# A change to a kernel

A Trainium2 kernel in Tile. Each change is traced through the code before it is run; then its result is given, and at the end why.

## The inputs

From the reference program:

~~~python
kernel_name = 'mk_macaron_d2_jaxref_r8_47e290'
~~~

The reference program's inputs, by name, type and shape:

~~~text
L0_attn_x: float32 [2, 1024, 128]
L0_attn_W_qkv: float32 [384, 128]
L0_attn_b_qkv: float32 [384]
L0_ffn_Win: float32 [128, 64]
L0_ffn_bin_: float32 [64]
L0_ffn_W1: float32 [64, 16]
L0_ffn_b1: float32 [64, 16]
L0_ffn_W2: float32 [64, 16]
L0_ffn_b2: float32 [64]
L0_ffn_Wout: float32 [64, 128]
L0_ffn_bout: float32 [128]
L1_attn_Wi_f: float32 [772, 128]
L1_attn_conv_w_f: float32 [512, 1, 4]
L1_attn_conv_b_f: float32 [512]
L1_attn_dt_bias_f: float32 [4]
L1_attn_A_log_f: float32 [4]
L1_attn_D_f: float32 [4]
L1_attn_norm_w_f: float32 [256]
L1_attn_Wo_f: float32 [128, 256]
L1_attn_Wi_b: float32 [772, 128]
L1_attn_conv_w_b: float32 [512, 1, 4]
L1_attn_conv_b_b: float32 [512]
L1_attn_dt_bias_b: float32 [4]
L1_attn_A_log_b: float32 [4]
L1_attn_D_b: float32 [4]
L1_attn_norm_w_b: float32 [256]
L1_attn_Wo_b: float32 [128, 256]
L1_ffn_gate_w: float32 [8, 128]
L1_ffn_w1: float32 [8, 128, 448]
L1_ffn_w2: float32 [8, 448, 128]
L1_ffn_w3: float32 [8, 128, 448]
~~~

## The kernel

This version passes the check below. Parts that the changes do not touch are left out, as marked.

~~~python
import math
from contextlib import ExitStack
from functools import partial
from itertools import chain
import numpy as np
import concourse.bass as bass
import concourse.tile as tile
from concourse import mybir
F32 = mybir.dt.float32
F32R = mybir.dt.float32r
I32 = mybir.dt.int32
AF = mybir.ActivationFunctionType
ALU = mybir.AluOpType
AX = mybir.AxisListType
PSUM = bass.MemoryType.PSUM
DRAM = bass.MemoryType.DRAM
B, T, D = 2, 1024, 128
NB = T // 128
E, CAP = 8, 320
NSLOT = E * CAP
FBS = (128, 128, 128, 64)
YB = 107
HOT = (6, 7)
WARM = 0
LOP = "PP"
KSE = "VAPP"
CHAIN = 3
NACT = 6
JORD = (4, 0, 5, 1, 6, 2, 7, 3)
EPS = 1e-5
SCALE = 1.0 / math.sqrt(8.0)
BOUND = 40.0
LG = "11"
YF = "00"
YA = "22"
HP = "00"
AHEAD, CVP, LB, LC = 1, 1, 4, 6
TICKS = 2
PRE1 = 16
BUFS = dict(**{"as": 1}, raw=2, yg=3, rd=3, L=2, cth=1, xdt=2, xde=2, zs=2, ym=3, H=2, yT=2, xb=2, Gm=2, avs=1, o=2, mxq=1, sh=1, shh=1, shl=1)
SLOTS = (dict(xT="0", xn="1", cc="23"), dict(xT="4", xn="5", cc="68", r="68", sg="9", P="012374"))
E0 = dict(M="012345")
G1 = dict(A="6", B="7")
E1 = dict(M=("234567", "234567", "23567"))
L0 = dict(C="0", Q="1", T="1", R="2", Z="2", Y="3")
L1 = dict(C="4", Q="5", T="5", R="6", Z="6", Y="7")
H0 = dict(A="1")
H1 = dict(A="5")
P1 = dict(A="7")
F0 = dict(M="0123456")
F1 = dict(M=("01234567", "01234567", "01234567", "012345"), O="67")
def _bc(ap, shape):
    return ap.broadcast_to(shape)
class Net:
    def __init__(self, ctx, tc, I, out, stages=6):
        self.tc, self.nc, self.I, self.out, self.stages = tc, tc.nc, I, out, stages
        ec = ctx.enter_context
        pool = lambda st, name, **k: st.enter_context(tc.tile_pool(name=name, bufs=1, reuse_waits="tile", **k))
        self.cst = ec(tc.tile_pool(name="cst", bufs=1))
        self.sm = ec(tc.tile_pool(name="sm", bufs=2))
        self.dr = ec(tc.tile_pool(name="dr", bufs=1, space=DRAM))
        self.wp = pool(ctx, "wp")
        k4 = pool(ctx, "k4")
        A = ExitStack()
        self.big = pool(A, "att")
        with ExitStack() as S:
            self.ps, self.k4 = pool(S, "psA", space=PSUM), pool(S, "k4A")
            self.phase((dict(t="0123456789abc"),) * 2, False, A="012", B="34567")
            self.setup()
            self.run(self.ffn0(0, weights=self.ffnw))
# ... lines 71 to 73 left out
            else:
                self.run(self.ffn0(1))
        self.k4 = k4
        if stages > 1:
            self.md = self.big2 = pool(A, "att2")
            with ExitStack() as S:
                self.ps = pool(S, "psB", space=PSUM)
                self.phase((dict(t="0123456"),) * 2, True, A="0", B="0")
                self.prep(0, 0)
                self.guard(0)
# ... lines 84 to 88 left out
        P = ExitStack()
        self.ps = pool(P, "psC", space=PSUM)
        self.phase(SLOTS, False)
        self.big, self.mw, self.md = pool(ctx, "rest"), pool(ctx, "mw"), pool(ctx, "mdB")
        if stages > 3:
            self.moew()
# ... lines 95 to 109 left out
        elif stages > 3:
            self.go(0, {}, self.gather(0))
            self.go(1, E1, chain(self.moe(1), self.gather(1)))
        for b, f in enumerate((F0, F1)):
            if stages > 5:
                self.go(b, f, self.moe(b, HOT if b else ()))
# ... lines 116 to 119 left out
    def go(self, b, banks, gen):
        self.banks[b] = banks
        for _ in gen:
            pass
    def store(self, b):
        for i in range(NB):
            self.nc.sync.dma_start(self.out[b, i * 128 : (i + 1) * 128, :], self.x[b][:, i, :])
            yield 0.2
    def early(self):
        if self.stages > 2:
            yield from self.ffn0(0, self.moe_pre if self.stages > 3 else None)
    def phase(self, slots, shadow, **banks):
        self.slots, self.shadow, self.banks, self.turn = slots, shadow, [banks, banks, {}, {}], {}
        self.wide = slots is SLOTS
        self.lnact = False
    @staticmethod
    def run(gen):
        for _ in gen:
            pass
    def pt(self, b, role, shape, name):
        q = self.banks[b].get(role) or self.banks[b]["M"]
        if not isinstance(q, str):
            q = q[min(self.step // 2, len(q) - 1)]
        k = self.turn[q] = self.turn.get(q, -1) + 1
        return self.ps.tile(shape, F32, name=name, tag="p" + q[k % len(q)], bufs=1)
    def t4(self, b, shape, name, role="t", dt=F32):
        q = self.slots[b].get(role) or self.slots[b]["t"]
        k = self.turn["s" + q] = self.turn.get("s" + q, -1) + 1
        c = q[k % len(q)]
        return (self.md if c in "789" and self.wide else self.k4).tile(shape, dt, name=name, tag="s" + c, bufs=1)
    def t1(self, b, shape, name, tag, dt=F32):
        return self.md.tile(shape, dt, name=name, tag=f"{tag}{b}", bufs=BUFS[tag])
    def ts(self, shape, name, b=0, dt=F32):
        n = math.prod(shape[1:])
        tag, bufs = ("ts1", 8) if n == 1 else ("ts16", 10) if n <= 16 else ("ts", 12)
        return self.sm.tile(shape, dt, name=name, tag=f"{tag}{b}", bufs=bufs)
    def ctile(self, name, shape, dt=F32):
        return self.cst.tile(shape, dt, name=name, tag=name)
    def cload(self, name, q=None, pool=None):
        ap = self.I[name]
        t = (pool or self.cst).tile(list(ap.shape), F32, name="c_" + name, tag="c_" + name)
        (q or self.nc.sync).dma_start(t, ap)
        return t
    def setup(self):
        nc, I = self.nc, self.I
        self.x, self.rt, self.lnout, self.lnh, self.ms, self.xc, self.cnt, self.sc, self.hot = [], {}, {}, {}, {}, {}, {}, {}, {}
        for b in range(B):
            self.x.append(self.ctile(f"x{b}", [128, NB, D]))
        self.loadx(0)
        self.fpk = self.wp.tile([128, 4, D], F32, name="fpk", tag="W2")
        self.win2 = self.fpk[:, 0]
# ... lines 171 to 176 left out
        nc.scalar.dma_start(self.bo, I["bout"])
        self.ident = c[:, 0:128]
        self.Ule = c[:, 128:256]
        self.Lge = c[:, 256:384]
# ... lines 181 to 187 left out
        self.slot = c[:, 756:762].rearrange("p (e j) -> p e j", e=2)
# ... lines 189 to 193 left out
        self.Xd = [self.dr.tile([NSLOT, D], F32, name=f"Xd{b}", tag=f"Xd{b}") for b in range(B)]
        self.vwd = self.dr.tile([len(HOT) * 2 * NB, 128], F32, name="vwd", tag="vwd")
        self.Yd = [self.dr.tile([NSLOT, D], F32, name=f"Yd{b}", tag=f"Yd{b}") for b in range(B)]
        self.gate = self.cload("gate", nc.scalar)
    def loadx(self, b):
        for h in range(2):
            rows = self.I["x"][b, h * 512 : (h + 1) * 512].rearrange("(i p) d -> p i d", p=128)
            self.nc.sync.dma_start(self.x[b][:, h * 4 : h * 4 + 4, :], rows)
    def warm(self):
        nc = self.nc
        z = self.t4(0, [128, 512], "z", dt=mybir.dt.bfloat16)
        nc.vector.memset(z, 0.0)
        for _ in range(WARM):
            nc.tensor.matmul(self.pt(0, "B", [128, 512], "pw"), z[:, 0:128], z, start=True, stop=True)
    def ffnw(self):
# ... lines 209 to 213 left out
        self.V = self.wp.tile([128, 8, D], F32, name="V", tag="W4")
        for j in range(8 - CHAIN):
            nc.gpsimd.tensor_scalar(self.V[:, j, :], wo2, self.w2c[:, j : j + 1], 0.5, ALU.mult, ALU.mult)
        pr = self.ctile("ffnpr", [128, 8])
        nc.vector.tensor_mul(pr, self.w2c, self.b1c)
# ... lines 219 to 229 left out
    def clear(self):
        nc = self.nc
        zz = self.t4(0, [128, 1024], "zz")
        nc.gpsimd.memset(zz, 0.0)
        for b in range(B):
            v = self.Xd[b].rearrange("(p r) d -> p (r d)", p=128)
            for s in range(0, 2560, 512):
                nc.sync.dma_start(v[:, s : s + 512], zz[:, 0:512])
            yield 1.0
    def mambaw(self):
        nc, I = self.nc, self.I
        self.wz = self.wp.tile([128, 512], F32, name="wz", tag="W2")
        nc.sync.dma_start(self.wz, I["wz"])
        nc.gpsimd.tensor_scalar(self.wz, self.wz, 0.5, 0.0, ALU.mult, ALU.add)
        self.wx = self.wp.tile([128, 2, 4, 128], F32, name="wx", tag="W4")
        nc.sync.dma_start(self.wx, I["wx"])
        self.wdt = self.cload("wdt", nc.sync, self.mw)
        mc = self.cload("mconv", nc.sync, self.mw)
        nc.vector.tensor_scalar(mc, mc, 0.5, None, ALU.mult)
        self.convw = mc[:, :, :, 0:4]
        self.convb = mc[:, :, :, 4:5]
        nw = self.cload("normw", nc.sync, self.mw)
        self.wo = self.cload("wo", nc.sync, self.mw)
        for d in range(2):
            for k in range(2):
                nc.vector.tensor_scalar(self.wo[:, d, k, :], self.wo[:, d, k, :], nw[:, d, k : k + 1], None, ALU.mult)
        hb = self.mw.tile([128, 2, 8], F32, name="hb", tag="hb")
        nc.sync.dma_start(hb, I["headp"].partition_broadcast(128))
        self.dtb = hb[:, 0, :]
        self.Abc = self.mw.tile([128, 8], F32, name="Abc", tag="Abc")
# ... lines 260 to 262 left out
        self.Dg = self.mw.tile([128, 4, 128], F32, name="Dg", tag="Dg")
# ... lines 264 to 267 left out
    def ln(self, b, h, half=False):
        nc = self.nc
        x = self.x[b]
        if self.lnh.get(b) is None:
            small = lambda name, w, n: self.sm.tile([128, NB] + w, F32, name=name, tag=f"{name}{b}", bufs=n)
# ... lines 273 to 279 left out
        xn, xT = self.lnout[b]
# ... lines 281 to 293 left out
        pt = self.pt(b, "A", [128, 512], "pt")
# ... lines 295 to 301 left out
        yield 1.0
    def proj(self, b, w, xT, n):
        ps = self.pt(b, "B", [128, 512], "proj")
        self.nc.tensor.matmul(ps, w, xT[:, n * 512 : (n + 1) * 512], start=True, stop=True)
        return ps
    def ffn0(self, b, then=None, weights=None):
# ... lines 308 to 316 left out
        xn, xT = self.lnout[b]
        x = self.x[b].rearrange("p i d -> p (i d)")
        for n in range(2):
# ... lines 320 to 336 left out
            else:
                nc.scalar.activation(s2, ps, AF.Identity, bias=self.bin2)
                po = self.pt(b, "B", [128, 4, D], "po")
                g, first = None, [True]
                def outs(r, w, last=False):
                    for i in range(4):
                        q = slice(i * 128, (i + 1) * 128)
                        nc.tensor.matmul(po[:, i, :], r[:, q], w, start=first[0], stop=last and i == 3)
                        first[0] = False
# ... lines 346 to 367 left out
    def attw(self):
# ... lines 369 to 371 left out
        self.bv = self.big.tile([128, D], F32, name="bv", tag="bv")
        nc.scalar.dma_start(self.bv, self.I["bv"].partition_broadcast(128))
        self.cs = self.cload("rope", nc.sync, self.big)
        qk = self.big.tile([128, 3, T], F32R, name="qk", tag="qk")
# ... lines 376 to 379 left out
        self.vaug = [self.big.tile([128, NB, 168], F32, name=f"va{b}", tag=f"va{b}") for b in range(B)]
# ... lines 381 to 383 left out
        self.shift = [self.dr.tile([32, T], F32, name=f"shift{b}", tag=f"shift{b}") for b in range(B)]
# ... lines 385 to 388 left out
    def flag(self):
# ... lines 390 to 404 left out
        fl = self.sm.tile([1, 1], I32, name="fl", tag="fl", bufs=1)
        nc.vector.tensor_scalar(fl, bm, (BOUND / (SCALE * (D + 1))) ** 2, None, ALU.is_gt)
        self.rv = nc.values_load(fl[0:1, 0:1], min_val=0, max_val=1)
    def qkv(self, b):
# ... lines 409 to 411 left out
        xn, xT = self.lnout[b]
        hl = [[self.big.tile([128, T], F32R, name="hl", tag="hl", bufs=8) for _ in range(2)] for _ in range(2)]
# ... lines 414 to 428 left out
                sub = nc.gpsimd.tensor_sub if self.shadow or LOP[t] == "P" else nc.vector.tensor_sub
# ... lines 430 to 444 left out
    def guard(self, b):
        nc, tc = self.nc, self.tc
        with tc.If(self.rv > 0):
            if True:
# ... lines 449 to 461 left out
                pm = self.pt(b, "A", [128, 128], "pm")
                nc.tensor.transpose(pm, mxq.rearrange("p h i -> p (h i)"), self.ident)
                sh = self.t1(b, [128, 128], "sh", "sh")
                nc.vector.tensor_scalar(sh, pm, -1.0, None, ALU.mult)
                shh = self.t1(b, [128, 128], "shh", "shh", F32R)
                shl = self.t1(b, [128, 128], "shl", "shl", F32R)
                nc.vector.tensor_copy(shh, sh)
                nc.vector.tensor_sub(shl, sh, shh.bitcast(F32))
                for h in range(16):
                    for t, s in enumerate((shh, shl)):
                        nc.sync.dma_start(
                            self.shift[b][2 * h + t, :].rearrange("(i q) -> i q", q=128),
                            s.bitcast(F32)[h * NB : (h + 1) * NB, :],
                        )
    def prep(self, b, hg):
        nc = self.nc
        qhl, khl = self.split[b]
        qS, kst = self.qS[hg % 2], self.kst
        src = slice(hg * 32, hg * 32 + 32)
        for t, (iq, ik) in enumerate(((0, 0), (0, 1), (1, 0))):
            dst = slice(t * 32, t * 32 + 32)
            nc.sync.dma_start(kst.bitcast(F32)[dst, :], khl[ik][src, :])
            nc.sync.dma_start(qS.bitcast(F32)[dst, :], qhl[iq][src, :])
        kS = self.big2.tile([128, 4, T], F32R, name="kS", tag="kS", bufs=2)
        for h in range(4):
            if (b or hg) or KSE[h] == "P":
                nc.gpsimd.tensor_scalar(kS[:, h, :], kst.bitcast(F32), self.hsel[:, h : h + 1], 1.0, ALU.mult, ALU.mult)
            elif KSE[h] == "A":
                nc.scalar.activation(kS[:, h, :], kst.bitcast(F32), AF.Copy, scale=self.hsel[:, h : h + 1])
            else:
                nc.vector.tensor_scalar(kS[:, h, :], kst.bitcast(F32), self.hsel[:, h : h + 1], None, ALU.mult)
        self.ready = qS, kS
    def shifts(self, b, hg):
        self.nc.sync.dma_start(self.ready[0].bitcast(F32)[96:104, :], self.shift[b][hg * 8 : hg * 8 + 8, :])
        return self.ready
    def attn(self, b, side):
        nc, tc = self.nc, self.tc
        va = self.vaug[b]
        S = {0: self.shifts(b, 0)}
        U = [(hg, n, kb) for hg in range(4) for n in range(2) for kb in range(NB)]
        P, av = {}, {}
        def scores(u):
            hg, n, kb = U[u]
            qS, kS = S[hg]
            P[u] = self.big2.tile([128, 4, 512], F32, name="P", tag="P", bufs=2)
            for pr in range(2):
                sc = self.ps.tile([128, 2, 512], F32, name="sc", tag="p2", bufs=3)
# ... lines 509 to 517 left out
        def values(u):
            hg, n, kb = U[u]
            if kb == 0:
                av[hg, n] = self.ps.tile([128, 512], F32, name="av", tag="av", bufs=1)
            p = P.pop(u)
            for h in range(4):
                c0 = (hg * 4 + h) * 9
                nc.tensor.matmul(
# ... lines 526 to 529 left out
                    stop=(kb == NB - 1),
                    tile_position=(0, h * 32),
                )
            if kb == NB - 1:
                avs = self.t1(b, [128, 512], "avs", "avs")
                nc.vector.tensor_copy(avs, av[hg, n])
                av[hg, n] = avs
        def finish(u):
            hg, n, kb = U[u]
            avs = av.pop((hg, n))
            pT = self.ps.tile([128, 2, 512], F32, name="pT", tag="p2", bufs=3)
            pT = pT[:, 0, :].rearrange("p (j h c) -> p j h c", j=4, h=4)
            for j in range(4):
                nc.tensor.transpose(pT[:, j].rearrange("p h c -> p (h c)"), avs[:, j * 128 : (j + 1) * 128], self.ident)
            rin = self.sm.tile([128, 4, 4, 1], F32, name="rin", tag="rin", bufs=2)
            nc.vector.reciprocal(rin, pT[:, :, :, 8:9])
            o = self.t1(b, [128, 4, 4, 8], "o", "o")
            nc.vector.tensor_tensor(o, pT[:, :, :, 0:8], _bc(rin, [128, 4, 4, 8]), ALU.mult)
            xs = self.x[b][:, n * 4 : n * 4 + 4, hg * 32 : hg * 32 + 32]
            nc.vector.tensor_add(xs, xs, o.rearrange("p j h c -> p j (h c)"))
        p0 = tc.cur_priority
        with tc.manual_schedule(engines={mybir.EngineType.PE, mybir.EngineType.Activation}):
            for u in range(len(U) + 2):
                if u < len(U):
                    hg, n, kb = U[u]
                    if n == 0 and kb == 2 and hg < 3:
                        self.prep(b, hg + 1)
                        S[hg + 1] = self.shifts(b, hg + 1)
                    scores(u)
                if 0 <= u - 1 < len(U):
                    values(u - 1)
                if u >= 2 and U[u - 2][2] == NB - 1:
                    finish(u - 2)
        with tc.high_priority(offset=tc.cur_priority - p0):
            self.run(side)
    def moew(self):
        nc = self.nc
        self.w13h, self.w13l = [], []
        self.w2 = self.big.tile([128, E, 4, D], F32, name="w2", tag="w2")
        nc.sync.dma_start(self.w2[:, :, 0:3, :], self.I["w2a"])
        for q in range(2):
            nc.sync.dma_start(self.w2[64 * q : 64 * q + 64, q::2, 3, :], self.I["w2b"][:, q::2])
        for e in range(E):
            t = self.big.tile([128, 2, 896], F32R, name="w13", tag=f"w13{e}")
            h, l = t[:, 0], t[:, 1]
            for k, c0 in enumerate(range(0, 896, 256)):
                c1 = min(c0 + 256, 896)
                raw = self.t1(1, [128, c1 - c0], "raw", ("xdt", "xde", "zs")[(4 * e + k) % 3])
                nc.sync.dma_start(raw, self.I["w13"][:, e, c0:c1])
                hk, lk = h[:, c0:c1], l[:, c0:c1]
                r0 = 64 * (e % 2)
                halves = ((), (), ((0, 128),), ((r0, r0 + 64),))[k]
                if k == 0:
                    nc.scalar.activation(hk, raw, AF.Copy, scale=0.5)
                    nc.vector.scalar_tensor_tensor(lk, raw, 0.5, hk.bitcast(F32), ALU.mult, ALU.subtract)
                else:
                    for p, q in halves:
                        nc.gpsimd.tensor_scalar(raw[:, p:q], raw[:, p:q], 0.5, 0.0, ALU.mult, ALU.add)
                    nc.scalar.activation(hk, raw, AF.Copy)
                    nc.vector.tensor_sub(lk, raw, hk.bitcast(F32))
            self.w13h.append(h), self.w13l.append(l)
    def route(self, b, h, hot):
        lim = float(hot[0] * CAP if hot else NSLOT)
        nc = self.nc
        xT = self.lnout[b, h]
        sh3 = [128, 4, E]
        pl = self.pt(b, "A", sh3, "pl")
        for i in range(4):
            nc.tensor.matmul(pl[:, i, :], xT[:, i * 128 : (i + 1) * 128], self.gate, start=True, stop=True)
        st = lambda name, shape=sh3, dt=F32: self.ts(shape, name, b, dt)
        mx = st("lmx", [128, 4, 1])
        nc.vector.tensor_reduce(mx, pl, AX.X, ALU.max)
        lg = st("lg")
        nc.vector.tensor_tensor(lg, pl, _bc(mx, sh3), ALU.subtract)
        yield 1.0
        ex = st("ex")
        nc.scalar.activation(ex, lg, AF.Exp)
        sme = st("sme", [128, 4, 1])
        nc.vector.tensor_reduce(sme, ex, AX.X, ALU.add)
        nc.vector.reciprocal(sme, sme)
        p = st("p")
        nc.vector.tensor_tensor(p, ex, _bc(sme, sh3), ALU.mult)
        desc = self.desc.rearrange("p (i e) -> p i e", e=E)
        ohs, ms = [], []
        cur = p
        for k in range(2):
# ... lines 616 to 623 left out
            nc.vector.tensor_tensor(oh, eq, _bc(mm, sh3), ALU.is_equal)
            ohs.append(oh), ms.append(m)
            if k == 0:
                cur = st("p2")
                nc.vector.scalar_tensor_tensor(cur, oh, -2.0, p, ALU.mult, ALU.add)
        small = lambda name, w, dt=F32, n=1: self.sm.tile([128] + w, dt, name=name, tag=f"{name}{b}", bufs=n)
# ... lines 630 to 634 left out
        M = st("M", [128, E, 4])
# ... lines 636 to 640 left out
        pp = self.pt(b, "A", [128, E * 4], "pp")
        nc.tensor.matmul(pp, self.Um1, Mf, start=True, stop=False)
        if h == 1:
            tot = st("tot", [128, E, 4])
            nc.vector.tensor_tensor(tot, inc, _bc(self.cnt[b][:, :, 3:4], [128, E, 4]), ALU.add)
            inc = tot
        nc.tensor.matmul(pp, self.ones, inc.rearrange("p e i -> p (e i)"), start=False, stop=True)
        big = st("big", [128, E * 4])
        nc.vector.tensor_scalar(big, pp, CAP + 0.5, 1e6, ALU.is_gt, ALU.mult)
        v = st("v", [128, E * 4])
        nc.vector.tensor_add(v, pp, self.soff)
        nc.vector.tensor_add(v, v, big)
        yield 1.0
        vv = v.rearrange("p (e i) -> p i e", i=4)
        q = slice(h * 4, h * 4 + 4)
        d = st("d", [128, 2, 4])
        for k in range(2):
# ... lines 658 to 664 left out
        if hot:
            dk, mk = self.hot[b]
            nc.gpsimd.tensor_copy(dk[:, :, q], d)
            for k in range(2):
                nc.gpsimd.tensor_scalar(mk[:, k, q], ms[k].rearrange("p i o -> p (i o)"), 0.5, 0.0, ALU.mult, ALU.add)
            dw = st("dw", [128, 2, 4])
        else:
# ... lines 672 to 677 left out
    def onehot(self, b, hot):
        nc = self.nc
        dk, mk = self.hot[b]
        vw = self.ts([128, len(hot), 2, NB], "vw", b)
        for n, e in enumerate(hot):
            a = self.ts([128, 2, NB], "hota", b)
            nc.vector.tensor_scalar(a, dk, float(e * CAP), None, ALU.is_ge)
            nc.vector.scalar_tensor_tensor(a, dk, float((e + 1) * CAP), a, ALU.is_lt, ALU.mult)
            for c, m in enumerate((dk, mk)):
                t = self.ts([128, 2, NB], "hott", b)
                nc.vector.tensor_mul(t, a, m)
                nc.vector.tensor_add(vw[:, n, c, :], t[:, 0], t[:, 1])
        w = len(hot) * 2 * NB
        pv = self.pt(b, "M", [w, 128], "pvw")
        nc.tensor.transpose(pv, vw.rearrange("p n c i -> p (n c i)"), self.ident)
        row = self.t1(b, [w, 128], "vwT", "yT")
        nc.vector.tensor_copy(row, pv)
        nc.sync.dma_start(self.vwd, row)
        rows = self.vwd.rearrange("(n c h i) t -> n c h (i t)", n=len(hot), c=2, h=2)
        P = self.P = {e: [self.t4(b, [YB, T], "P", "P") for _ in range(3)] for e in hot}
        loads = [(n, h) for n in range(len(hot)) for h in range(2)]
        vu = {}
        def load(n, h):
            vu[n, h] = [self.t1(0, [YB, 512], "vb", tag) for tag in ("rd", "L")]
            for c, t in enumerate(vu[n, h]):
                nc.sync.dma_start(t, rows[n, c, h].partition_broadcast(YB))
        load(*loads[0])
        yield
        for k, (n, h) in enumerate(loads):
            v, u = vu[n, h]
            if k + 1 < len(loads):
                load(*loads[k + 1])
            for j in range(3):
                o = P[hot[n]][j][:, h * 512 : (h + 1) * 512]
                ins = nc.vector.tensor_scalar(o, v, self.slot[:YB, n, j : j + 1], None, ALU.is_equal)
                self.tc.keep_in_program_order(ins)
                nc.gpsimd.tensor_mul(o, o, u)
                yield
    def moe_pre(self, b, h, hot=(), full=False):
        nc, tc = self.nc, self.tc
        yield from self.ln(b, h, not full)
        yield from self.route(b, h, hot)
        xn = self.lnout[b][0]
        ix = self.rt[b][0]
        if h == 0:
            self.sc[b] = []
        for i in range(h * 4, h * 4 + 4):
            for k in range(2):
                ins = nc.gpsimd.indirect_dma_start(
                    out=self.Xd[b],
                    out_offset=bass.IndirectOffsetOnAxis(ap=ix[:, k, i : i + 1], axis=0),
                    in_=xn[:, i, :],
                    in_offset=None,
                    bounds_check=NSLOT - 1,
                    oob_is_err=False,
                )
                for q in self.sc[b]:
                    tc.declare_no_dep(ins.ins, q.ins, reason="the rows of a scatter are disjoint")
                self.sc[b].append(ins)
            yield 2.2
    def moe(self, b, hot=()):
        nc = self.nc
        xs, gs = {}, {}
        def mm(ps, e, c0, n=128):
            w = slice(c0, c0 + n)
            wh, wl, (xh, xl) = self.w13h[e], self.w13l[e], xs[e]
            nc.tensor.matmul(ps, wh[:, w], xh, start=True, stop=False)
            nc.tensor.matmul(ps, wh[:, w], xl, start=False, stop=False)
            nc.tensor.matmul(ps, wl[:, w], xh, start=False, stop=True)
        def gated(th, u, p1, p3):
            nc.scalar.activation(th, p1, AF.Tanh)
            nc.vector.scalar_tensor_tensor(u, th, 1.0, p3, ALU.add, ALU.mult)
            nc.vector.tensor_mul(u, u, p1)
        def block(e, f):
            p1, p3 = self.pt(b, "M", [128, CAP], "ph1"), self.pt(b, "M", [128, CAP], "ph3")
            mm(p1, e, (0, 128, 512)[f])
            mm(p3, e, (256, 384, 640)[f])
            u = self.t1(b, [128, CAP], "u", ("xdt", "xde", "zs")[f])
            gated(self.t1(b, [128, CAP], "th", "ym"), u, p1, p3)
            gs.setdefault(e, []).append(u)
        def tail(e):
            p = self.pt(b, "M", [128, CAP], "pht")
            mm(p, e, 768)
            th = self.t1(b, [128, CAP], "th", "ym")
            if e % 2 == 0:
                gs["t"] = self.t1(b, [128, CAP], "u", "H")
            u = gs["t"]
            gs[e].append(u)
            r, q = slice(64 * (e % 2), 64 * (e % 2) + 64), slice(64 - 64 * (e % 2), 128 - 64 * (e % 2))
            gated(th[r], u[r], p[r], p[q])
        self.step = 0
        self.xload(b, 0, xs)
        side = self.onehot(b, hot) if hot else iter(())
        for e in range(E):
            self.step = e
            block(e, 0)
            if e != 1:
                next(side, None)
            yield 1.4
            if e > 0:
                self.yout(b, e - 1, gs, hot)
            if hot and e == hot[0]:
                yield from self.gather(b)
            if e < E - 1:
                self.xload(b, e + 1, xs)
            yield 2.0
            for f in (1, 2):
                block(e, f)
                if e > 0:
                    next(side, None)
                yield 1.4
            tail(e)
            yield 0.7
        self.yout(b, E - 1, gs, hot)
        if hot:
            for h in range(2):
# ... lines 794 to 796 left out
    def gather(self, b, blocks=range(NB)):
# ... lines 798 to 800 left out
        for i in blocks:
            for k in range(2):
                yg = self.t1(b, [128, D], "yg", "yg")
                nc.gpsimd.indirect_dma_start(
                    out=yg,
                    out_offset=None,
                    in_=Yd,
                    in_offset=bass.IndirectOffsetOnAxis(ap=ixg[:, k, i : i + 1], axis=0),
                    bounds_check=NSLOT - 1,
                    oob_is_err=False,
                )
                xi = self.x[b][:, i, :]
                nc.vector.scalar_tensor_tensor(xi, yg, wk[:, k, i : i + 1], xi, ALU.mult, ALU.add)
            yield 2.2
    def xload(self, b, e, xs):
        nc = self.nc
        Xd = self.Xd[b]
        r0 = e * CAP
        xd = self.t1(b, [YB, 3, D], "xd", "rd")
        nc.sync.dma_start(xd[:, 0:2, :], Xd[r0 : r0 + 2 * YB, :].rearrange("(j p) d -> p j d", p=YB))
        nc.sync.dma_start(xd[:, 2, :], Xd[r0 + CAP - YB : r0 + CAP, :])
        px = self.pt(b, "X", [128, CAP], "px")
        for j in range(3):
            s0 = min(j * YB, CAP - YB)
            nc.tensor.transpose(px[:, s0 : s0 + YB], xd[:, j, :], self.ident[:YB, :YB])
        hl = self.t4(b, [128, 2, CAP], "xhl", "cc", F32R)
        xh, xl = hl[:, 0], hl[:, 1]
        nc.scalar.activation(xh, px, AF.Copy)
        nc.vector.tensor_sub(xl, px, xh.bitcast(F32))
        xs[e] = xh, xl
    def yout(self, b, e, gs, hot=()):
        nc = self.nc
        Yd = self.Yd[b]
        py = self.pt(b, "X", [YB, 3, D], "py")
        for j in range(3):
            s0 = min(j * YB, CAP - YB)
            sl = slice(s0, s0 + YB)
            for f in range(3):
                nc.tensor.matmul(py[:, j, :], gs[e][f][:, sl], self.w2[:, e, f, :], start=(f == 0), stop=False)
            r0 = 64 * (e % 2)
            nc.tensor.matmul(
                py[:, j, :],
                gs[e][3][r0 : r0 + 64, sl],
                self.w2[r0 : r0 + 64, e, 3, :],
                start=False,
                stop=True,
                tile_position=(r0, 0),
            )
        y = self.t1(b, [YB, 3, D], "y", "L")
        nc.scalar.copy(y, py)
        if e in hot:
            if e == hot[0]:
                self.acc = [self.pt(b, "O", [128, 4, D], "acc") for _ in range(2)]
            for h in range(2):
                for i in range(4):
                    for j in range(3):
                        q = h * 512 + i * 128
                        nc.tensor.matmul(
                            self.acc[h][:, i, :],
                            self.P[e][j][:, q : q + 128],
                            y[:, j, :],
                            start=(e == hot[0] and i + j == 0),
                            stop=(e == hot[-1] and i == 3 and j == 2),
                        )
            return
        r0 = e * CAP
        nc.sync.dma_start(Yd[r0 : r0 + 2 * YB, :].rearrange("(j p) d -> p j d", p=YB), y[:, 0:2, :])
        nc.sync.dma_start(Yd[r0 + 2 * YB : r0 + CAP, :], y[3 * YB - CAP :, 2, :])
    def conv(self, d, qt, xT):
        nc = self.nc
        W = T // 4
        cc = self.t4(d, [128, 4, W], "cc", "cc")
        t0 = qt * W
        edge = qt == (0 if d == 0 else 3)
        w0, wn = (t0, W) if edge else (t0 - 3 if d == 0 else t0, W + 3)
        o0 = t0 - w0
        for j in range(4):
            ps = self.pt(2 + d, "C", [128, wn], "pcv")
            nc.tensor.matmul(ps, self.wx[:, d, j, :], xT[:, w0 : w0 + wn], start=True, stop=True)
            c = cc[:, j, :]
            cw = self.convw[:, d, j]
            nc.scalar.activation(c, ps[:, o0 : o0 + W], AF.Identity, bias=self.convb[:, d, j], scale=cw[:, 3:4])
# ... lines 883 to 891 left out
            if j % 2:
                th = self.t1(d, [128, 2, W], "cth", "rd")
                c = cc[:, j - 1 : j + 1, :]
                nc.scalar.activation(th, c, AF.Tanh)
                nc.vector.scalar_tensor_tensor(c, th, 1.0, c, ALU.add, ALU.mult)
        return cc
    def steps(self, b, n):
        nc, sm = self.nc, self.sm
        xT = self.lnout[b][1]
        sh = [128, NB, 8]
        mt = lambda name, shape, dt=F32: sm.tile(shape, dt, name=name, tag=f"{name}{b}", bufs=1)
        if self.ms.get(b) is None:
            self.ms[b] = mt("dt", sh), mt("dA", sh), mt("ee", [128, 3, 2, NB, 4])
        dt, dA, ee = self.ms[b]
        hh = [128, 4, 8]
        k = slice(n * 4, n * 4 + 4)
        pd = self.pt(b, "A", hh, "pd")
        for i in range(4):
            c = n * 4 + i
            nc.tensor.matmul(pd[:, i, :], xT[:, c * 128 : (c + 1) * 128], self.wdt, start=True, stop=True)
        v = self.ts(hh, "dv", b)
        nc.vector.tensor_tensor(v, pd, _bc(self.dtb.unsqueeze(1), hh), ALU.add)
# ... lines 914 to 928 left out
        nc.vector.scalar_tensor_tensor(q, q, 2.0, z, ALU.add, ALU.mult)
        nc.vector.scalar_tensor_tensor(dt[:, k], v, 0.0, q, ALU.max, ALU.add)
        nc.vector.tensor_tensor(dA[:, k], dt[:, k], _bc(self.Abc.unsqueeze(1), hh), ALU.mult)
        yield 4.0
        pc = self.pt(b, "A", [128, 3, 2, 4, 4], "pc")
# ... lines 934 to 940 left out
        for d in range(2):
            nc.vector.tensor_mul(ee[:, 1, d, k], ee[:, 1, d, k], dt[:, k, 4 * d : 4 * d + 4])
        yield 1.0
    def rates(self, d, a, msk):
        four = [128, 4, 128]
        rd = self.t1(d, four, "rd", "rd")
        self.nc.gpsimd.tensor_tensor(rd, _bc(msk.unsqueeze(1), four), _bc(a.unsqueeze(2), four), ALU.mult)
        return rd
    def prelude(self, b):
        self.ms[b] = None
        for h in (1, 0):
            yield from self.gather(b, range(h * 4 + 3, h * 4 - 1, -1))
            yield from self.ln(b, h)
            yield from self.steps(b, h)
    def post(self, b, hot=()):
        for h in range(2):
            yield from self.moe_pre(b, h, hot, True)
    def scan(self, post):
# ... lines 959 to 961 left out
        H = [None, None]
        A, Bs = {}, {}
        def on(flags, d):
            return flags[d] == "1"
        def ch(i, d):
            return i if d == 0 else NB - 1 - i
        def part_a(b, i, d):
# ... lines 969 to 984 left out
            L = self.t1(d, [128, 4, 128], "L", "L")
# ... lines 986 to 1048 left out
        def part_c(b, i, d):
            ci = ch(i, d)
            yf, rs = Bs.pop((b, i, d))
            pT = self.pt(2 + d, "T", [128, 3, 128], "pTm")
            for j in range(2):
                nc.tensor.transpose(pT[:, j, :], yf[:, j * 128 : (j + 1) * 128], self.ident)
            yT = self.t1(d, [128, 2, 128], "yT", "yT")
            nc.scalar.copy(yT, pT[:, 0:2, :])
            for j in range(2):
                nc.tensor.matmul(pT[:, 2, :], yT[:, j, :], self.wo[:, d, j, :], start=(j == 0), stop=(j == 1))
            xi = self.x[b][:, ci, :]
            nc.vector.scalar_tensor_tensor(xi, pT[:, 2, :], rs, xi, ALU.mult, ALU.add)
        S = [(b, i, d) for b in range(B) for i in range(NB) for d in (1, 0)]
        def cv(k):
            if k < len(S):
                b, i, d = S[k]
                q = ch(i, d) // 2
                xc[b, d, q] = self.conv(d, q, self.lnout[b][1])
        sides = [self.prelude(1)]
        def tick():
            for _ in range(TICKS):
                if sides and next(sides[0], None) is None:
                    sides.pop(0)
        for k in range(0, 4 * AHEAD, 4):
            cv(k)
            cv(k + 1)
        for k in range(len(S) + LC):
# ... lines 1076 to 1079 left out
            if 0 <= k - LC:
                part_c(*S[k - LC])
                if k - LC == len(S) // 2 - 1 and post:
                    sides.append(self.post(0))
                    self.banks[0] = H0
            if 0 <= k - LB < len(S):
# ... lines 1086 to 1094 left out
def _consts():
    f = np.float32
    i = np.arange(128)
    k, m = i[:, None], i[None, :]
    ident = (k == m).astype(f)
    ule = (k <= m).astype(f)
    lge = (k >= m).astype(f)
# ... lines 1102 to 1107 left out
    desc = np.broadcast_to((8 - np.arange(32) % 8).astype(f), (128, 32))
    soff = np.broadcast_to(((np.arange(32) // 4) * CAP - 1).astype(f), (128, 32))
    row = np.where(i < 96, (i % 32) // 8, np.where(i < 104, (i - 96) // 2, 9))
    hsel = (row[:, None] == np.arange(4)[None, :]).astype(f)
    s0 = np.array([0, YB, CAP - YB])
    slot = np.array(HOT)[None, :, None] * CAP + s0[None, None, :] + i[:, None, None]
    slot[: 3 * YB - CAP, :, 2] = -1
    slot = slot.reshape(128, 6).astype(f)
    return np.concatenate([kgt, klt], 1), np.concatenate([ident, ule, lge, um1, ones, headm, scanm, desc, soff, hsel, slot], 1)
def _rope():
    f = np.float32
    freqs = (f(1.0) / np.power(f(10000.0), np.arange(0, 8, 2, dtype=f) / f(8))).astype(f)
    ang = (np.arange(T, dtype=f)[:, None] * freqs[None, :]).astype(f)
    cos, sin = np.cos(ang).astype(f), np.sin(ang).astype(f)
    ch = np.arange(128)
    i = (ch % 8) // 2
    c = cos[:, i].T
    s = sin[:, i].T * np.where(ch % 2 == 0, f(-1), f(1))[:, None]
    return np.stack([c, s], 1).astype(f)
def _arrays(inp):
    g = {k: np.asarray(v) for k, v in inp.items()}
    A = {}
# ... lines 1130 to 1132 left out
    Win, Wout = g["L0_ffn_Win"], g["L0_ffn_Wout"]
    A["win2"] = np.concatenate([Win, Win], 1)
    two = lambda a: np.concatenate([a[:, :8], a[:, 8:]], 0)
    b = g["L0_ffn_bin_"][:, None]
    b2 = g["L0_ffn_b2"][:, None]
    A["ffnc"] = np.concatenate(
        [
            np.concatenate([b, b], 0),
            two(g["L0_ffn_W1"]),
            two(g["L0_ffn_b1"]),
            two(g["L0_ffn_W2"]),
            np.concatenate([b2, np.zeros_like(b2)], 0),
        ],
        1,
    )
    A["wout2"] = np.concatenate([Wout, Wout], 0)
    A["bout"] = g["L0_ffn_bout"][None]
    W, bb = g["L0_attn_W_qkv"], g["L0_attn_b_qkv"]
    sw = np.arange(128) ^ 1
    q, k, v = W[:128], W[128:256], W[256:]
    A["wqkv"] = np.stack([q.T, q[sw].T, k.T, k[sw].T, v.T], 1)
    A["bqk"] = np.stack([bb[:128], bb[:128][sw], bb[128:256], bb[128:256][sw]], 1)
    A["bqkrow"] = bb[None, :256]
    A["bv"] = bb[256:]
    A["gate"] = g["L1_ffn_gate_w"].T
    w1, w3 = g["L1_ffn_w1"], g["L1_ffn_w3"]
    tail = np.stack([w1[:, :, 384:], w3[:, :, 384:]], 2)
    tail[1::2] = tail[1::2, :, ::-1]
    blocks = [w1[:, :, :256], w3[:, :, :256], w1[:, :, 256:384], w3[:, :, 256:384], tail.reshape(E, D, 128)]
    A["w13"] = np.concatenate(blocks, 2).transpose(1, 0, 2)
    w2 = g["L1_ffn_w2"]
    A["w2a"] = w2[:, :384].reshape(E, 3, 128, D).transpose(2, 0, 1, 3)
    A["w2b"] = w2[:, 384:].transpose(1, 0, 2)
    Wi = [g["L1_attn_Wi_f"], g["L1_attn_Wi_b"]]
    A["wz"] = np.concatenate([w[:256].T for w in Wi], 1)
    A["wx"] = np.stack([w[256:768].T.reshape(128, 4, 128) for w in Wi], 1)
    A["wdt"] = np.concatenate([w[768:].T for w in Wi], 1)
    cv = []
    for s in "fb":
        w = g[f"L1_attn_conv_w_{s}"].reshape(4, 128, 4)
        c = g[f"L1_attn_conv_b_{s}"].reshape(4, 128, 1)
        cv.append(np.concatenate([w, c], 2).transpose(1, 0, 2))
    A["mconv"] = np.stack(cv, 1)
    A["normw"] = np.stack([g[f"L1_attn_norm_w_{s}"].reshape(2, 128).T for s in "fb"], 1)
    A["wo"] = np.stack([g[f"L1_attn_Wo_{s}"].T.reshape(2, 128, 128).transpose(1, 0, 2) for s in "fb"], 1)
    A["headp"] = np.stack([np.concatenate([g[f"L1_attn_{n}_{s}"] for s in "fb"]) for n in ("dt_bias", "A_log")], 0)
    A["dcol"] = np.concatenate([np.repeat(g[f"L1_attn_D_{s}"], 64).reshape(2, 128).T for s in "fb"], 1)
    return {k: np.ascontiguousarray(v) for k, v in A.items()}
def build(nc, arrays, stages=6):
    I = {
        k: nc.dram_tensor(f"in_{k}_dram", v.shape, mybir.dt.from_np(v.dtype), kind="ExternalInput").ap()
        for k, v in arrays.items()
    }
    out = nc.dram_tensor("out_0_dram", (B, T, D), F32, kind="ExternalOutput").ap()
    with tile.TileContext(nc, schedule_with_timeline_sim=True) as tc, ExitStack() as ctx:
        Net(ctx, tc, I, out, stages)
def kernel(**inputs):
    import concourse.bacc as bacc
    from concourse.bass_utils import run_bass_kernel_spmd
    A = _arrays(inputs)
    nc = bacc.Bacc("TRN2", target_bir_lowering=False, num_devices=1)
    build(nc, A)
    r = run_bass_kernel_spmd(nc, [{f"in_{k}_dram": v for k, v in A.items()}], core_ids=[0])
    return r.results[0]["out_0_dram"]
~~~

## The check

Each version is built for the chip and then run in the instruction-level simulator with its race detector on. The run must end, and the outputs must be finite and agree with the reference within bounds. A version can fail by a data race, a semaphore race, a deadlock, NaN or inf, wrong values, a read of memory that it has not written, or a refusal by the build. The simulator fills memory that was never written with NaN and refuses most reads of bytes that still belong to an earlier tile. Tile gives a tile its slot at its first write; tiles of one tag take their slots in the order in which the code first writes them, while other ready work may be reordered; a deadlock over slots is found when the kernel is built.

## Change 1, to the kernel above

~~~diff
--- before.py
+++ after.py
@@ -32,13 +32,15 @@
 BOUND = 40.0
 LG = "11"
 YF = "00"
-YA = "22"
+YA = "11"
+GL = "PVPV"
+YT = "A"
 HP = "00"
 AHEAD, CVP, LB, LC = 1, 1, 4, 6
 TICKS = 2
 PRE1 = 16
 BUFS = dict(**{"as": 1}, raw=2, yg=3, rd=3, L=2, cth=1, xdt=2, xde=2, zs=2, ym=3, H=2, yT=2, xb=2, Gm=2, avs=1, o=2, mxq=1, sh=1, shh=1, shl=1)
-SLOTS = (dict(xT="0", xn="1", cc="23"), dict(xT="4", xn="5", cc="68", r="68", sg="9", P="012374"))
+SLOTS = (dict(xT="0", xn="1", cc="23"), dict(xT="4", xn="1", cc="56", r="56", sg="2", P="01234w"))
 E0 = dict(M="012345")
 G1 = dict(A="6", B="7")
 E1 = dict(M=("234567", "234567", "23567"))
@@ -146,7 +148,8 @@
         q = self.slots[b].get(role) or self.slots[b]["t"]
         k = self.turn["s" + q] = self.turn.get("s" + q, -1) + 1
         c = q[k % len(q)]
-        return (self.md if c in "789" and self.wide else self.k4).tile(shape, dt, name=name, tag="s" + c, bufs=1)
+        pool, tag = (self.wp, "W4") if c == "w" else (self.k4, "s" + c)
+        return pool.tile(shape, dt, name=name, tag=tag, bufs=1)
     def t1(self, b, shape, name, tag, dt=F32):
         return self.md.tile(shape, dt, name=name, tag=f"{tag}{b}", bufs=BUFS[tag])
     def ts(self, shape, name, b=0, dt=F32):
@@ -565,10 +568,7 @@
     def moew(self):
         nc = self.nc
         self.w13h, self.w13l = [], []
-        self.w2 = self.big.tile([128, E, 4, D], F32, name="w2", tag="w2")
-        nc.sync.dma_start(self.w2[:, :, 0:3, :], self.I["w2a"])
-        for q in range(2):
-            nc.sync.dma_start(self.w2[64 * q : 64 * q + 64, q::2, 3, :], self.I["w2b"][:, q::2])
+        self.w2 = self.big.tile([128, E // 2, 7, 2, D], F32R, name="w2", tag="w2")
         for e in range(E):
             t = self.big.tile([128, 2, 896], F32R, name="w13", tag=f"w13{e}")
             h, l = t[:, 0], t[:, 1]
@@ -588,6 +588,17 @@
                     nc.scalar.activation(hk, raw, AF.Copy)
                     nc.vector.tensor_sub(lk, raw, hk.bitcast(F32))
             self.w13h.append(h), self.w13l.append(l)
+            if e % 2:
+                for q in range(2):
+                    self.wsplit(e // 2, q)
+    def wsplit(self, p, q):
+        nc = self.nc
+        n = 4 - q
+        raw = self.t1(1, [128, n, D], "raw", ("L", "rd")[q])
+        nc.sync.dma_start(raw, self.I["w2"][:, p, 4 * q : 4 * q + n, :])
+        hi, lo = (self.w2[:, p, 4 * q : 4 * q + n, t, :] for t in range(2))
+        nc.scalar.activation(hi, raw, AF.Copy)
+        nc.gpsimd.tensor_sub(lo, raw, hi.bitcast(F32))
     def route(self, b, h, hot):
         lim = float(hot[0] * CAP if hot else NSLOT)
         nc = self.nc
@@ -744,27 +755,29 @@
             nc.tensor.matmul(ps, wh[:, w], xh, start=True, stop=False)
             nc.tensor.matmul(ps, wh[:, w], xl, start=False, stop=False)
             nc.tensor.matmul(ps, wl[:, w], xh, start=False, stop=True)
-        def gated(th, u, p1, p3):
+        def gated(f, th, uh, ul, p1, p3):
             nc.scalar.activation(th, p1, AF.Tanh)
-            nc.vector.scalar_tensor_tensor(u, th, 1.0, p3, ALU.add, ALU.mult)
-            nc.vector.tensor_mul(u, u, p1)
+            nc.vector.scalar_tensor_tensor(th, th, 1.0, p3, ALU.add, ALU.mult)
+            nc.vector.tensor_mul(th, th, p1)
+            nc.scalar.activation(uh, th, AF.Copy)
+            (nc.gpsimd if GL[f] == "P" else nc.vector).tensor_sub(ul, th, uh.bitcast(F32))
         def block(e, f):
             p1, p3 = self.pt(b, "M", [128, CAP], "ph1"), self.pt(b, "M", [128, CAP], "ph3")
             mm(p1, e, (0, 128, 512)[f])
             mm(p3, e, (256, 384, 640)[f])
-            u = self.t1(b, [128, CAP], "u", ("xdt", "xde", "zs")[f])
-            gated(self.t1(b, [128, CAP], "th", "ym"), u, p1, p3)
-            gs.setdefault(e, []).append(u)
+            uh, ul = (self.t1(c, [128, CAP], "u", ("xdt", "xde", "zs")[f], F32R) for c in range(2))
+            gated(f, self.t1(b, [128, CAP], "th", "ym"), uh, ul, p1, p3)
+            gs.setdefault(e, []).append((uh, ul))
         def tail(e):
             p = self.pt(b, "M", [128, CAP], "pht")
             mm(p, e, 768)
             th = self.t1(b, [128, CAP], "th", "ym")
             if e % 2 == 0:
-                gs["t"] = self.t1(b, [128, CAP], "u", "H")
-            u = gs["t"]
-            gs[e].append(u)
+                gs["t"] = [self.t1(c, [128, CAP], "u", "H", F32R) for c in range(2)]
+            uh, ul = gs["t"]
             r, q = slice(64 * (e % 2), 64 * (e % 2) + 64), slice(64 - 64 * (e % 2), 128 - 64 * (e % 2))
-            gated(th[r], u[r], p[r], p[q])
+            gated(3, th[r], uh[r], ul[r], p[r], p[q])
+            gs[e].append((uh[r], ul[r]))
         self.step = 0
         self.xload(b, 0, xs)
         side = self.onehot(b, hot) if hot else iter(())
@@ -831,21 +844,20 @@
     def yout(self, b, e, gs, hot=()):
         nc = self.nc
         Yd = self.Yd[b]
+        pT = self.pt(b, "X", [128, CAP], "pyT")
+        p, q = e // 2, e % 2
+        r = slice(64 * q, 64 * q + 64)
+        for f, (uh, ul) in enumerate(gs.pop(e)):
+            wh, wl = (self.w2[r, p, 6, t, :] if f == 3 else self.w2[:, p, 3 * q + f, t, :] for t in range(2))
+            for k, (w, u) in enumerate(((wh, uh), (wh, ul), (wl, uh))):
+                pos = dict(tile_position=(64 * q, 0)) if f == 3 else {}
+                nc.tensor.matmul(pT, w, u, start=(f + k == 0), stop=(f == 3 and k == 2), **pos)
+        yT = self.t1(b, [128, CAP], "yTe", "ym")
+        (nc.scalar.copy if YT == "A" else nc.vector.tensor_copy)(yT, pT)
         py = self.pt(b, "X", [YB, 3, D], "py")
         for j in range(3):
             s0 = min(j * YB, CAP - YB)
-            sl = slice(s0, s0 + YB)
-            for f in range(3):
-                nc.tensor.matmul(py[:, j, :], gs[e][f][:, sl], self.w2[:, e, f, :], start=(f == 0), stop=False)
-            r0 = 64 * (e % 2)
-            nc.tensor.matmul(
-                py[:, j, :],
-                gs[e][3][r0 : r0 + 64, sl],
-                self.w2[r0 : r0 + 64, e, 3, :],
-                start=False,
-                stop=True,
-                tile_position=(r0, 0),
-            )
+            nc.tensor.transpose(py[:, j, :], yT[:, s0 : s0 + YB], self.ident)
         y = self.t1(b, [YB, 3, D], "y", "L")
         nc.scalar.copy(y, py)
         if e in hot:
@@ -1161,8 +1173,8 @@
     blocks = [w1[:, :, :256], w3[:, :, :256], w1[:, :, 256:384], w3[:, :, 256:384], tail.reshape(E, D, 128)]
     A["w13"] = np.concatenate(blocks, 2).transpose(1, 0, 2)
     w2 = g["L1_ffn_w2"]
-    A["w2a"] = w2[:, :384].reshape(E, 3, 128, D).transpose(2, 0, 1, 3)
-    A["w2b"] = w2[:, 384:].transpose(1, 0, 2)
+    main = w2[:, :384].reshape(E // 2, 6, 128, D)
+    A["w2"] = np.concatenate([main, w2[:, 384:].reshape(E // 2, 1, 128, D)], 1).transpose(2, 0, 1, 3)
     Wi = [g["L1_attn_Wi_f"], g["L1_attn_Wi_b"]]
     A["wz"] = np.concatenate([w[:256].T for w in Wi], 1)
     A["wx"] = np.stack([w[256:768].T.reshape(128, 4, 128) for w in Wi], 1)
~~~

### Trace

1. Hunks in order.
 - Constants: `YA` becomes "11"; `GL` and `YT` are new. `SLOTS[1]` moves: xn to tag s1 (shared with batch 0), cc and r to s5/s6, sg to s2, `P` to s0–s4 plus "w".
 - `t4`: "w" goes to pool wp, tag W4; all else goes to k4.
 - `moew`/`wsplit`: w2 becomes [128,4,7,2,128] F32R, filled from raw tiles in tags L1 and rd1.
 - `gated`/`block`/`tail`: u becomes a pair (uh, ul) in tags xdt0/1, xde0/1, zs0/1, H0/1; th (ym) is computed in place.
 - `yout`: new PSUM tile pyT, SBUF tile yTe in ym, three transposes into py.
 - `_arrays`: key w2 replaces w2a and w2b.

2. `YA` is read only in lines left out (part_a/part_b or near). The changed string may select another path there. Which path cannot be told; this stays an open risk without evidence.

3. Shapes of w2. `main` is [8,384,128] reshaped to (4,6,128,128): even expert of a pair at 0..2, odd at 3..5. The tail [8,64,128] becomes (4,1,128,128): rows 0–63 even, 64–127 odd. Concatenated and transposed, it is [128,4,7,128]. `wsplit(p,0)` copies 0..3 and `wsplit(p,1)` has n=3 and copies 4..6, so all seven blocks get hi and lo. `yout` reads `3 * q + f`, largest 3+2=5, and index 6 with rows `r`. For e=5: p=2, q=1, blocks 3, 4, 5, tail rows 64–127. These agree.

4. Is every w2 byte written before its read? `if e % 2` fires at e=1,3,5,7, for p=0..3, q=0,1. `nc.scalar.activation(hi, raw, AF.Copy)` and `nc.gpsimd.tensor_sub(lo, ...)` write t=0 and t=1. GpSimd touches SBUF only, which the Trainium skill's PSUM page requires. Raw is 4·128·4 = 2048 B, the size of `L` and `rd` tiles, so those slots do not grow.

5. Space. w2 grows from 16384 to 28672 B, 12288 more. Tags s7, s8, s9 leave mdB: s7 held `P` (4096 B) and s8 held cc (4·256·4 = 4096 B); s9 held sg, whose size is left out. k4 already carries s0..s6 from the phase with `t="0123456"`. W4 is 4096 B for V and wx, and a `P` tile is 1024·4 = 4096 B. The u tags of both suffixes existed already for batches 0 and 1, at 1280 B. The total cannot be formed from the printed lines; the known part nearly balances.

6. Can s1, shared by both batches' xn, lock up? The scan's conv reads `self.lnout[b][1]`, which is xT, so xn matters to the transposes in `ln` and to the scatter. Within the scan, `sides` runs `prelude(1)` and then the appended `post(0)` one after the other, so xn(1) is finished before xn(0) is opened. An earlier overlap would only make one tile wait on scatters that need nothing from the other tile. No cycle follows from these lines.

7. Roles r and sg exist only for slot 1 of `SLOTS`, so in that phase their callers use b=1; those callers are left out, and `ffn0`'s printed `outs(r, w)` suggests it. If `ffn0(1)` runs beside `moe(0)`, sg in s2 alternates with xhl from "23". An sg release would need ffn work; an xhl release needs `mm` of its expert. Neither is printed as needing the other, so the tags queue rather than form a cycle.

8. `P` in moe(1): order 0,1,2 for expert 6, then 3,4,w for expert 7. Earlier owners are xT(0), xn, cc(0), xT(1) and wx, whose last readers (the route, the scatter, the last conv, moe(0)) all stand before moe(1) in the code. xhl for b=1 uses s5/s6, apart from `P`. Tile makes the first writes wait. Closed.

9. u lifetimes, bufs=2. Trip e=0: block(0,0) takes xdt slot A in each suffix. Trip e=1: block(1,0) takes B, then `yout(0)` reads A. Trip e=2: block(2,0) takes A, freed by `yout(0)`. xde and zs are read before their next writes. H is taken at e=0 and e=2; `yout(1)` at e=2 precedes `tail(2)`. Last trip: `yout(7)` follows the loop. `gs.pop(e)` yields four pairs: three from blocks, then one from tail, in f order.

10. `gated`: th = tanh(p1), then (th+1)·p3, then ·p1, in place with identical patterns. Each vector instruction has at most one PSUM input. In tail, th[r], uh[r] and ul[r] share partitions, so the vector subtraction for f=3 has both SBUF inputs in one quadrant, clear of the hang on the VectorE page. Is uh read before written? ACT writes it in the preceding line, and Tile supplies the wait. GL has four entries for f=0..3.

11. ym has 3 bufs: th per block plus yTe. Each th is last read by the subtraction in the same call; yTe is released by the transposes of the same `yout`. No holder depends on a later ym tile.

12. `yout` arithmetic. lhsT w is [K,128] and rhs is [K,320], so pT is [128 d, 320 slots], 1280 B, one bank. `start` is true only at f=0,k=0; `stop` at f=3,k=2; the group of 12 has the bank alone. Terms wh·uh+wh·ul+wl·uh drop only lo·lo. The tail has K=64 at partitions 64q with `tile_position=(64 * q, 0)`, matching the operands' start partition. Could its row tile collide with the full-array matmuls in the bank? The removed code likewise put a K=64 tile at (r0,0) after K=128 ones in the py bank; only F32R is new, and the Trainium skill's TensorE page gives no bar to it.

13. Transposes: yT[:, s0:s0+107] with s0 = 0, 107, 213, last column 319; output [107,128] at j, 1536 B in all, identity 128×128 F32. Nothing accumulates, so cleared bits do no harm. Every column of yT is written by `nc.scalar.copy`.

14. Banks. Extra pyT tiles shift the rotation of M. For F1, step 6 and 7 index 6//2=3, "012345", which leaves 6 and 7 to acc, opened in `yout(6)` at step 7. Earlier holders of 6 and 7 end their reads before. `yout(7)` still has step 7. No conflict.

15. Weighing: no printed line gives a fault. The riskiest access is the tail's F32R half-array matmul on w2[r, p, 6] and uh[r], closed by `uh, ul = gs["t"]` with `gs[e].append((uh[r], ul[r]))` and the matching tile position. Remaining doubt lies in the unseen `YA` path, the unseen sg and r callers, and the space sum. The forecast is a pass.

Verdict before the run: it passes the check (chance of passing: 77 in 100).

### Result

The version passed the check.

## Why change 1 passed

A near version deadlocked:

~~~text
DeadlockException: Deadlock detected!
Tile xhl_11783 (needed by I-11784, InstActivation from kernel.py::840) is waiting for a slot of tag 's6' of pool 'k4' (bufs=1); all of that tag's slots are held by P_11373.
Tile pyT_11852 (needed by I-11853, InstMatmult from kernel.py::853) is waiting for a slot of tag 'p4' of pool 'psC' (bufs=1); all of that tag's slots are held by px_11779.
Tile xhl_11882 (needed by I-11883, InstActivation from kernel.py::840) is waiting for a slot of tag 's5' of pool 'k4' (bufs=1); all of that tag's slots are held by P_11372.
If the tiles on a line above must be live at the same time, raise bufs= for their tag or give some of them another tag.
[cut]
~~~

From that version to this one:

~~~diff
--- before.py
+++ after.py
@@ -41,5 +41,5 @@
 PRE1 = 16
 BUFS = dict(**{"as": 1}, raw=2, yg=3, rd=3, L=2, cth=1, xdt=2, xde=2, zs=2, ym=3, H=2, yT=2, xb=2, Gm=2, avs=1, o=2, mxq=1, sh=1, shh=1, shl=1)
-SLOTS = (dict(xT="0", xn="1", cc="23"), dict(xT="4", xn="1", cc="56", r="56", sg="2", P="012356"))
+SLOTS = (dict(xT="0", xn="1", cc="23"), dict(xT="4", xn="1", cc="56", r="56", sg="2", P="01234w"))
 E0 = dict(M="012345")
 G1 = dict(A="6", B="7")
@@ -149,5 +149,6 @@
         k = self.turn["s" + q] = self.turn.get("s" + q, -1) + 1
         c = q[k % len(q)]
-        return self.k4.tile(shape, dt, name=name, tag="s" + c, bufs=1)
+        pool, tag = (self.wp, "W4") if c == "w" else (self.k4, "s" + c)
+        return pool.tile(shape, dt, name=name, tag=tag, bufs=1)
     def t1(self, b, shape, name, tag, dt=F32):
         return self.md.tile(shape, dt, name=name, tag=f"{tag}{b}", bufs=BUFS[tag])
~~~

The easiest place to break is the home of the six `P` tiles. `onehot` writes them one at a time while experts still run. `yout` reads `P[7]` only after the last `xload`, so each keeps its single buffer until near the end of `moe(1)`. Meanwhile each `xload(1, ...)` needs an `xhl` slot from `cc="56"`. The two sets must not meet. In this version `P="01234w"` holds s0 to s4, plus tag W4 of pool `wp` through `(self.wp, "W4") if c == "w"`.

The near version had `P="012356"`. By the tag order, 0, 1, 2 go to expert 6 and 3, 5, 6 to expert 7. The message agrees: `P_11372` holds s5 and `P_11373` holds s6, and two `xhl` tiles wait for them. `px_11779` keeps p4, likely because its `xhl` activation cannot run, so `pyT_11852` waits too. `P[7]` is freed only by `yout(7)`, which needs the `xhl` of expert 7; that tile comes from the same two tags and is written no earlier than the waiting ones: a cycle. The message shows tiles that wait while another tile holds the only slot of their tag, and the setup text puts the taking of a slot at the first write; Tile releases it only after the tile's last access. W4 is otherwise printed for `V` and `wx`, whose work precedes `moe(1)`. Tile found the cycle while building, so the near version gave no program.

On a chip. No chip run of this version is shown, and a pass in the simulator leaves that open.

The trace in hindsight. The forecast was right. Step 8 decided it: "xhl for b=1 uses s5/s6, apart from `P`" is the fact that the near version violated, though the step does not say that an overlap would close a cycle through `yout(7)`, and step 15 names a different access as riskiest. One phrase is not borne out: step 5 says that "the known part nearly balances", but the printed sizes free 8192 B (s7 and s8) against 12288 B added, and only the unprinted size of sg could close the gap. The trace's counts recompute: w2 grows by 12288 B, P and W4 are 4096 B, and the last transposed column is 319. Step 2 (`YA`), step 5 (space) and step 7 (callers of r and sg, with `ffn0` a guess) rested on left-out lines. The pass settles those doubts for the build and the simulator: the `YA` path, the space and the shared tags.

To carry over. When tiles that live across a loop move to other single-buffer tags, list the tags that the loop body still takes each trip, and check that none is held by a tile whose last reader comes after that trip.
